# A change to a kernel

A Trainium2 kernel in raw Bass. Each change is traced through the code before it is run; then its result is given, and at the end why.

## The kernel

This version passes the check below. Parts that the changes do not touch are left out, as marked.

~~~python
from contextlib import ExitStack
import concourse.bass as bass
import numpy as np
from concourse import mybir
P = 128
TILES_A_GROUP = 2
GROUPS_A_STEP = 4
GROUPS_A_SET = 104
SETS = 8
BLOCK = 3
NODES_A_BUCKET = 256
def weight_columns(d, a, ed, sh1, sh2, e, h1, h2, out):
    k = d // P
    return {
        "wd": (P, (k, a)), "wt": (P, (P // ed * a,)), "bt": (P, (a,)), "bt_part": (P, (3,)), "wf_node": (a, (a,)), "wf_time": (a, (a,)), "wu": (a + 1, (d,)),
        "w1": (P, (k, sh1)), "we1": (P, (e, k, h1)), "w2": (P, (k, sh2)), "w3": (P, (out,)), "we2": (P, (e, h2)),
        "we3": (P, (e // 2, out)), "b3": (9 * (e + 1), (out,)), "b3_part": (9 * (e + 1), (3,)), "spread": (9 * (e + 1), (e // 2, P)), "wg": (P, (k, e)), "bg": (P, (e,)),
        "b_d": (a, (1,)), "b_f": (a, (1,)), "b_1": (P, (k,)), "b_2": (P, (1,)), "b_e1": (P, (e,)), "b_e2": (P, (e // 2,)),
    }
def gnn_ffn(nc, x, src_e, src_g, attr, weights, dims, out):
    f32r, f16, u16 = mybir.dt.float32r, mybir.dt.float16, mybir.dt.uint16
    f32, bf16, i32 = mybir.dt.float32, mybir.dt.bfloat16, mybir.dt.int32
    ALU, ACT, AX = mybir.AluOpType, mybir.ActivationFunctionType, mybir.AxisListType
    N, D = x.shape
    D, A, ED, SH1, SH2, E_, H1, H2, OUT = dims
    NT = -(-N // P)
    ET = src_e.shape[1]
    GT, GS, GP = TILES_A_GROUP, GROUPS_A_STEP, GROUPS_A_SET
    G = GT * P
    NGR = ET // GT
    TS = GT * GS
    NS = ET // TS
    SPS = GP // GS
    assert NGR == SETS * GP and NS == SETS * SPS
    HB = NODES_A_BUCKET // P
    NB = -(-NT // HB)
    SH = NODES_A_BUCKET.bit_length() - 1
    RG = (G + NB * (BLOCK - 1)) // BLOCK
    assert RG <= P and NB < P
    SETS_OF_PART = (3, 3, 2)
    SETS_OF_SORT = (1, 2, 2, 2, 1)
    NPARTS, NSORTS = len(SETS_OF_PART), len(SETS_OF_SORT)
    set_cuts = [sum(SETS_OF_PART[:k]) for k in range(NPARTS + 1)]
    sort_cuts = [sum(SETS_OF_SORT[:k]) for k in range(NSORTS + 1)]
    parts = [(set_cuts[k] * SPS, set_cuts[k + 1] * SPS) for k in range(NPARTS)]
    part_of = [k for k, (s0, s1) in enumerate(parts) for _ in range(s0, s1)]
    ng = [(s1 - s0) * GS for s0, s1 in parts]
    CH, CL, CR = 256, 2, 2
    CSH = CH.bit_length() - 1
    loads = [-(-(n * RG // CH + NB) // CL) for n in ng]
    n_ch = [n * CL for n in loads]
    offs_at = [sum(n_ch[:k]) for k in range(NPARTS)]
    ONE, MID, LOW, LO, PW = A, A + 1, 2 * A + 1, 3 * A + 1, 3 * A + 2
    ROW = BLOCK * PW
    SW = A + 1
    BW = HB * SW
    Z = 32
    ENDS = CH // Z
    TN = 4
    NG = -(-NT // TN)
    K = D // P
    assert (A, D, H1, H2, E_, SH1, SH2, OUT) == (64, 256, 128, 64, 4, 256, 128, 256)
    EPS = 1e-5
    BIG = float(1 << 17)
    nt = [min(TN, NT - TN * g) for g in range(NG)]
    rows = [[min(P, N - (TN * g + t) * P) for t in range(nt[g])] for g in range(NG)]
    tables = [nc.dram_tensor(f"table{k}", (n * CH, ROW), bf16, kind="Internal").ap() for k, n in enumerate(n_ch)]
    fused_dram = nc.dram_tensor("fused_node", (NG * A, TN * P), f32, kind="Internal").ap()
    x_ln = nc.dram_tensor("x_ln", (NG * P, TN * D), f32, kind="Internal").ap()
    with ExitStack() as ctx:
        def sb(name, shape, dt):
            return ctx.enter_context(nc.sbuf_tensor(name, shape, dt))
        def sem(name):
            return ctx.enter_context(nc.semaphore(name))
        NATTR, NPAY, NROWS, NTB, NSLOT, NXA = 3, 2, 7, 4, 3, 3
# ... lines 76 to 105 left out
        w_all = sb("w_all", list(weights.shape), f32)
        views, at, starts = {}, 0, {}
        for name, (used, shape) in weight_columns(*dims).items():
            free = int(np.prod(shape))
            v = w_all[0:used, at:at + free]
            starts[name] = at
            at += free
            if len(shape) > 1:
                names = "abc"[:len(shape)]
                v = v.rearrange(f"p ({' '.join(names)}) -> p {' '.join(names)}", **dict(zip(names[1:], shape[1:])))
            views[name] = v
# ... lines 117 to 126 left out
        HIGH_BITS = -(1 << 12)
        we3 = views["we3"]
        b3, b3_part = views["b3"], views["b3_part"]
        S = 9 * (E_ + 1)
# ... lines 131 to 145 left out
        big_col = sb("big_col", [P, 1], f32)
        end_col = sb("end_col", [P, 1], f32)
        first_rank = sb("first_rank", [P, E_], f32)
        SUMS = (NB + 1) * BW
        sums_all = sb("sums", [P, max(SUMS, Z * ROW // 2)], f32)
        sums = sums_all[:, 0:SUMS]
        offs = sb("offs", [1, sum(n_ch)], i32)
        load_rows = sb("load_rows", [1, sum(loads)], i32)
        tot_i = sb("tot_i", [1, 1], i32)
        last_load = sb("last_load", [1, 1], f32)
        ARENA = 32640
        arena = sb("arena", [P, ARENA], f32)
        top = [0]
        def carve(shape, dt, partitions=P):
            free = int(np.prod(shape))
            words = free if dt in (f32, i32) else (free + 1) // 2
            a = arena[0:partitions, top[0]:top[0] + words]
            top[0] += words
            assert top[0] <= ARENA, top[0]
            if dt != f32:
                a = a.bitcast(dt)[:, 0:free]
            if len(shape) == 1:
                return a
            names = "abcd"[:len(shape)]
            return a.rearrange(f"p ({' '.join(names)}) -> p {' '.join(names)}",
                               **dict(zip(names[1:], shape[1:])))
        hi = carve([ET], bf16)
        lo = carve([ET], bf16)
        codes = carve([NGR, GT, 2], f16)
        keys = carve([G, SETS], u16, GP)
        idx_key = carve([G], f32, GP)
        NGM, NCM = max(ng), max(n_ch)
        cnt_i = carve([NGM], i32)
        n_blocks = carve([NGM], f32)
        blocks_to = carve([NGM], f32)
        zeros_row = carve([NGM], f32)
        place = cnt_i.bitcast(f32)
        begin = [carve([n, 2], f16) for n in ng]
        hop = [carve([n, 2], bf16) for n in ng]
        col_i = carve([2], i32)
        col_f = carve([6], f32)
        iota_end = carve([ENDS], f32)
        zero_f = carve([ENDS], f32)
        zero_v = carve([ENDS], f32)
        zero_idx = [carve([ENDS], i32) for _ in range(NPARTS)]
        iota_chunk = carve([max(NCM, BLOCK * P)], f32)
        started = carve([NCM], bf16)
        SM = max(SETS_OF_SORT)
        sort_u = [carve([G * SM], u16, GP) for _ in range(2)]
        sort_f = [carve([G * SM], f32, GP) for _ in range(2)]
        sort_t = [carve([G * SM], f32, GP) for _ in range(2)]
        sort_zero = zeros_row[0:GP, 0:G]
        attr_in = [carve([2, P], f32) for _ in range(NATTR)]
        pay = [carve([TS, PW], f32) for _ in range(NPAY)]
        TC = CL * CR * BLOCK
        iota_16 = carve([BLOCK * P], f16)
        slot_hot = [carve([TS, BLOCK * P], f16) for _ in range(NSLOT)]
        begun = [carve([GS, P], f16) for _ in range(NSLOT)]
        dest = [carve([GS], i32) for _ in range(3)]
        row_buf = [carve([BLOCK, PW], bf16) for _ in range(NROWS)]
        tab_lo = [carve([TC, 2], f16) for _ in range(2)]
        shared_from = top[0]
        tab = [carve([CL, CR, ROW], bf16) for _ in range(NTB)]
        hot = [carve([TC, NODES_A_BUCKET], f16), w_all[:, w1_at:w1_end].bitcast(f16).rearrange("p (t c) -> p t c", c=NODES_A_BUCKET)]
        loop_from = top[0]
        top[0] = shared_from
        W1_PIECES = 8
        b3_high = carve([OUT], bf16, S)
        b3_mid = carve([OUT], bf16, S)
        b3_rest = carve([OUT], f32, S)
        b3_sum = carve([OUT], f32, S)
        w1_top = carve([(w1_end - w1_at) // W1_PIECES], f32)
        top[0] = shared_from
        src_i = carve([ET], i32)
        src_j = carve([ET], i32)
        in_bucket = [carve([NGM, GT], bf16) for _ in range(2)]
        assert top[0] <= loop_from
        idx_i = carve([G], i32, GP)
        bt_high = carve([A], bf16)
        bt_mid = carve([A], bf16)
        bt_rest = carve([A], f32)
        bt_sum = carve([A], f32)
        srcg_i = carve([G, SETS], i32, GP)
        used_0 = top[0]
        top[0] = loop_from
        xa = [carve([D], f32) for _ in range(NXA)]
        xn_a = carve([D], f32)
        xs_a = carve([D], f32)
        xt_a = carve([K, P], f32)
        nf_a = carve([P], f32, A)
        fused_a = [carve([P], f32, A) for _ in range(2)]
        stat_a = carve([6], f32)
        mv_a = [carve([2], f32) for _ in range(2)]
        sd_a = carve([1], f32)
        rs_a = [carve([1], f32) for _ in range(2)]
        rs_one = [carve([1], f32) for _ in range(2)]
        shift_a = [carve([1], f32) for _ in range(2)]
        used_1 = top[0]
        top[0] = 0
        cnt = carve([TN], f32)
        rcnt = carve([TN], f32)
        ntf = carve([TN, A], f32)
        ntf_t = carve([TN * P], f32, A)
        fused_in = [carve([TN * P], f32, A) for _ in range(2)]
        pre = carve([TN * P], f32, A)
        fused = carve([TN * P], f32, A + 1)
        xs = [carve([TN, D], f32) for _ in range(2)]
        x1 = [carve([TN, D], f32) for _ in range(2)]
        xn = carve([TN, D], f32)
        stat = carve([TN, 6], f32)
        mv = carve([TN, 2], f32)
        var_eps = carve([TN], f32)
        minus_half = carve([TN], f32)
        rs = carve([TN], f32)
        yt = carve([K, TN * P], f32)
        yt_top = carve([K, TN * P], f32)
        h1 = carve([K, TN * P], f32)
        h2 = carve([TN * P], f32)
        e1 = carve([E_, TN * P], f32)
        e2r = carve([2, TN * P], f32)
        e2 = carve([2, TN * P], f32)
        lg = carve([TN, E_], f32)
        gm = carve([TN], f32)
        ge = carve([TN, E_], f32)
        sel1 = carve([TN, E_], f32)
        sel2 = carve([TN, E_], f32)
        sc = carve([TN, E_], f32)
        m1 = carve([TN], f32)
        m2 = carve([TN], f32)
        mt = carve([TN], f32)
        wa = carve([TN], f32)
        wb = carve([TN], f32)
        w4 = carve([TN, E_], f32)
        w4_high = carve([TN, E_], bf16)
        w4_rest = carve([TN, E_], f32)
        w4_mid = carve([TN, E_], bf16)
        w5 = carve([TN, 3, 3, E_ + 1], f32)
        w5_t = carve([TN * P], bf16, S)
        o = [carve([TN, D], f32) for _ in range(2)]
        assert max(used_0, used_1, top[0]) <= ARENA, (used_0, used_1, top[0])
        moved = ctx.enter_context(nc.psum_tensor("moved", [P, 4 * 512], f32))
        bank = [moved[:, 512 * i:512 * (i + 1)] for i in range(4)] + [ctx.enter_context(nc.psum_tensor(f"bank{i}", [P, 512], f32)) for i in range(4, 8)]
        def b3d(a, n, m):
            return a.unsqueeze(2).to_broadcast([a.shape[0], n, m])
        def b3r(a, n, m):
            return a.unsqueeze(1).to_broadcast([a.shape[0], n, m])
        def pairs(a, n):
            return a.rearrange("p (c u) -> p c u", u=2).unsqueeze(1).to_broadcast([P, n, a.shape[1] // 2, 2])
        def each_pair(a, n):
            return a.unsqueeze(2).to_broadcast([P, a.shape[1], n // 2, 2])
        def in_pairs(a):
            return a.rearrange("p t (c u) -> p t c u", u=2)
        zsrc = sums_all[:].bitcast(bf16)
        idx_f = iota_chunk[0:GP, 0:G]
        SIZE = {name: i + 1 for i, name in enumerate((
            "cnt", "halved", "n_blocks", "blocks_to", "rows_i", "chunks_i", "rows_f", "chunks", "first", "row0", "place", "begin", "placed", "hop_f", "hop0", "hop1",
            "units_i", "units_f", "end", "unit0", "zero_f", "zero_v", "zero_idx", "started", "offs", "total", "half", "half_f", "load_rows"))}
        SIZE_PS = {name: i + 1 for i, name in enumerate(("begin", "hop", "offs"))}
        def size_no(k, name):
            return k * len(SIZE) + SIZE[name]
        def size_ps_no(k, name):
            return k * len(SIZE_PS) + SIZE_PS[name]
        STAGES = []
        for k in range(1, G.bit_length()):
            STAGES.append((1 << (k - 1), True))
            STAGES += [(1 << d, False) for d in range(k - 2, -1, -1)]
        NST = len(STAGES)
        MIDDLE = ("split", "runs", "blocks", "places")
        SORT_STEPS = 2 * NST + len(MIDDLE) + 1
        def middle_ops(b):
            n = SETS_OF_SORT[b]
            return (2, 3 + n, 4, 4 + n)
        def sort_ops(b):
            return 4 * NST + sum(middle_ops(b)) + 1
        def sort_no(b):
            return sum(sort_ops(q) for q in range(b))
        sort_windows = [None, (1, 20), (29, 72), (81, 124), (133, 174)]
        assert all(w is None or w[1] % 2 == 0 and w[1] + 2 * SETS_OF_SORT[b] < sort_cuts[b] * SPS for b, w in enumerate(sort_windows))
        sort_at, code_at = {}, {}
        for b in range(1, NSORTS):
            s0, s1 = sort_windows[b]
            for i in range(SORT_STEPS):
                sort_at.setdefault(s0 + i * (s1 - s0) // SORT_STEPS, []).append((b, i))
            for q in range(SETS_OF_SORT[b]):
                code_at[s1 + 1 + 2 * q] = (b, q)
        def code_no(b, q):
            return sort_cuts[b] + q + 1
        node_at = {}
        NODE_STEPS = {"load": 0, "stats": 1, "root": 2, "inverse": 3, "normed": 4, "keep_x": 5, "transposes": 5, "evacuate": 5, "down": 6, "down_relu": 6, "fuse": 7, "keep": 7, "store": 8}
        for a in range(NT):
            for name, k in NODE_STEPS.items():
                node_at.setdefault(1 + 2 * a + k, []).append((a, name))
        bucket_at, sizes_at, ends_at = {}, {}, {}
        at = 2
        for k in range(1, NPARTS):
            for b in range(NB):
                bucket_at.setdefault(at + b // 2, []).append((k, b))
            at += -(-NB // 2) + 1
            sizes_at[at] = k
            at += 1
        for k in range(1, NPARTS):
            for r in range(ENDS):
                ends_at[at] = (k, r)
                at += 1
        assert at < parts[0][1]
        b3_at = 4
        w1_pieces_at = {6 + 2 * c: c for c in range(W1_PIECES)}
        sum_first = [sum(loads[:k]) for k in range(NPARTS)]
        N_LOADS = sum(loads)
        LAST = NPARTS - 1
        turn_at = {}
        for k in range(LAST):
            start, stop = parts[k + 1][0] + 4, parts[k + 1][1] + 1
            n_turns = loads[k] + 2
            for i in range(n_turns):
                turn_at.setdefault(start + i * (stop - start) // n_turns, []).append((k, i - 1))
        last_turns = [(LAST, n) for n in range(-1, loads[LAST] + 1)]
        n_steps = max(NS + 2, max(node_at) + 1)
        ZB, SB, MB = 4, (5, 6), 7
        moved8 = moved[:].rearrange("p (s c) -> p s c", c=256)
        z = bank[ZB][:, :].rearrange("p (t a) -> p t a", a=A)
        dest_ps = bank[MB][:, 400:400 + GS]
        def part_of_pay(s, c0, n):
            return pay[s % NPAY][:, :, c0:c0 + n]
        def upper(s, c0, n):
            return pay[s % NPAY].bitcast(bf16)[:, :, 2 * c0 + 1:2 * (c0 + n):2]
        def scattered(n):
            return 16 * (n // NROWS + 1)
        def sum_bank(t, c):
            return bank[SB[t % 2]][:, c * BW:(c + 1) * BW]
        def bucket_tiles(k):
            return hi[:, parts[k][0] * TS:parts[k][1] * TS]
        BX, BO, BH, BS, BG = (0, 1), (2, 3), (4, 5), 6, 7
        U = {name: i for i, name in enumerate(("h1_0", "h1_1", "e1_0", "e1_1", "h2", "e1_2", "e2_0", "e1_3", "e2_1"))}
        TOP, WEIGH = 15, 9
        def hid_no(g, name):
            return 9 * g + U[name] + 1
        def half(i, t):
            return bank[i[t // 2]][:, (t % 2) * D:(t % 2 + 1) * D]
        def full_tiles(g):
            return sum(r == P for r in rows[g])
        def landed(g, per_group):
            return sum(per_group(q) for q in range(g % 2, g + 1, 2)) * 16
        def x_dmas(g):
            return (full_tiles(g) > 0) + (full_tiles(g) < nt[g])
        def turn_loads(k, n):
            if n == -1:
                return range(min(NTB - 1, loads[k]))
            return range(n + NTB - 1, min(n + NTB, loads[k]))
        def sync_program(e):
            e.dma_start(src_i, src_e).then_inc(s_src, 16)
            e.dma_start(srcg_i, src_g).then_inc(s_src_g, 16)
            e.dma_start(w_all[:], weights).then_inc(s_w, 16)
            def load_attr(n):
                if n >= NATTR:
                    e.wait_ge(s_z, n - NATTR + 1)
                e.dma_start(attr_in[n % NATTR], attr[:, n, :, :]).then_inc(s_attr[n % NATTR], 16)
            row_reg = e.alloc_register("row")
            def load_table(k, n):
                t = sum_first[k] + n
                if n == 0:
                    e.wait_ge(s_size, size_no(k, "load_rows"))
                if t >= NTB:
                    e.wait_ge(s_sum_ps, CL * (t - NTB + 1))
                if n == 0:
                    for g in range(parts[k][1] * GS - NROWS, parts[k][1] * GS):
                        e.wait_ge(s_scatter[g % NROWS], scattered(g))
                e.reg_load(row_reg, load_rows[0:1, t:t + 1])
                row = e.snap(row_reg, min_val=0, max_val=(loads[k] - 1) * CL * CH)
                e.dma_start(tab[t % NTB], tables[k][bass.ds(row, CL * CH), :].rearrange("(c p r) w -> p c r w", p=P, r=CR)).then_inc(s_table[t % NTB], 16)
            for n in range(NATTR):
                load_attr(n)
            for step in range(n_steps):
                for k, n in turn_at.get(step, []):
                    for m in turn_loads(k, n):
                        load_table(k, m)
                if step and step + NATTR - 1 < NS:
                    load_attr(step + NATTR - 1)
                for a, name in node_at.get(step, []):
                    g, t = a // TN, a % TN
                    if name == "load":
                        if a >= NXA:
                            e.wait_ge(s_xs_a, a - NXA + 1)
                        else:
                            e.wait_ge(s_lo_all, 1)
                            e.wait_ge(s_bias, 7)
                            e.wait_ge(s_keys, 2)
                        e.dma_start(xa[a % NXA][0:rows[g][t], :], x[a * P:a * P + rows[g][t], :]).then_inc(s_x[a % NXA], 16)
                    if name == "keep_x":
                        e.wait_ge(s_xs_a, a + 1)
                        e.dma_start(x_ln[g * P:(g + 1) * P, t * D:(t + 1) * D], xs_a).then_inc(s_xln[a % 2], 16)
                    if name == "store":
                        e.wait_ge(s_fused_a, a + 1)
                        e.dma_start(fused_dram[g * A:(g + 1) * A, t * P:(t + 1) * P], fused_a[a % 2]).then_inc(s_fused_out[a % 2], 16)
            for k, n in last_turns:
                for m in turn_loads(k, n):
                    load_table(k, m)
            def load_xs(g):
                if g >= 2:
                    e.wait_ge(s_x1, landed_x1(g - 2))
                e.dma_start(xs[g % 2][:, 0:nt[g], :].rearrange("p t d -> p (t d)"), x_ln[g * P:(g + 1) * P, 0:nt[g] * D]).then_inc(s_xln_in[g % 2], 16)
                if g >= 2:
                    e.wait_ge(s_pre, g - 1)
                e.dma_start(fused_in[g % 2][:, 0:nt[g] * P], fused_dram[g * A:(g + 1) * A, 0:nt[g] * P]).then_inc(s_fused_in[g % 2], 16)
            def landed_x1(g):
                return 2 * (g + 1)
            e.wait_ge(s_added, N_LOADS * CL)
            for a in range(NT - 2, NT):
                e.wait_ge(s_xln[a % 2], 16 * (a // 2 + 1))
                e.wait_ge(s_fused_out[a % 2], 16 * (a // 2 + 1))
            load_xs(0)
            for i in range(NG + 1):
                if i + 1 < NG:
                    load_xs(i + 1)
                if i:
                    g = i - 1
                    full, r0 = full_tiles(g), g * TN * P
                    e.wait_ge(s_o, g + 1)
                    if full:
                        e.dma_start(out[r0:r0 + full * P, :].rearrange("(t p) d -> p t d", p=P), o[g % 2][:, 0:full, :]).then_inc(s_out[g % 2], 16)
                    if full < nt[g]:
                        e.dma_start(out[r0 + full * P:N, :], o[g % 2][0:rows[g][-1], full, :]).then_inc(s_out[g % 2], 16)
            for g in range(max(0, NG - 2), NG):
                e.wait_ge(s_out[g % 2], landed(g, x_dmas))
        def tensor_program(e):
            def count_bucket(k, b):
                i = k * NB + b
                e.wait_ge(s_in_bucket, i + 1)
                if b == 0 and k:
                    e.wait_ge(s_size, size_no(k - 1, "load_rows"))
                for j in range(GT):
                    mm = e.matmul(bank[SB[0]][:, 0:ng[k]], pick_bucket[:, P - 1 - b:2 * P - 1 - b], in_bucket[i % 2][:, 0:ng[k], j], start=b == 0 and j == 0, stop=b == NB - 1 and j == GT - 1)
                mm.then_inc(s_bucket_ps, 1)
            def sizes(k):
                ps = bank[SB[0]]
                e.wait_ge(s_size, size_no(k, "chunks"))
                e.matmul(ps[:, 500:501], below[:], col_f[:, 1:2], start=True, stop=True)
                e.matmul(ps[:, 0:ng[k]], below[:], n_blocks[:, 0:ng[k]], start=True, stop=True).then_inc(s_size_ps, 1)
                e.wait_ge(s_size, size_no(k, "placed"))
                e.matmul(ps[:, 0:ng[k]], step_back[:], place[:, 0:ng[k]], start=True, stop=True).then_inc(s_size_ps, 1)
                e.wait_ge(s_size, size_no(k, "started"))
                e.matmul(ps[0:1, 500:501], end_col[:], col_f[:, 2:3], start=True, stop=True)
                e.matmul(ps[0:1, 0:n_ch[k]], ones_bf[0:NB + 1, 0:1], started[0:NB + 1, 0:n_ch[k]], start=True, stop=True).then_inc(s_size_ps, 1)
            def turn_codes(b, q):
                e.wait_ge(s_sort, sort_no(b + 1))
                n = SETS_OF_SORT[b]
                code = sort_t[0][:, 0:G * n].rearrange("p (i s) -> p i s", s=n)
                for j in range(GT):
                    mm = e.transpose(bank[MB][:, j * GP:(j + 1) * GP], code[:, j * P:(j + 1) * P, q], ident[0:GP, 0:GP])
                mm.then_inc(s_code_ps, 1)
            def features(s):
                e.wait_ge(s_attr[s % NATTR], 16 * (s // NATTR + 1))
                if s:
                    e.wait_ge(s_low, s)
                e.matmul(z, ones_bf[:], b3r(bias_bf[:], TS, A), start=True, stop=False, skip_group_check=True)
                for q in range(2):
                    mm = e.matmul(bank[ZB][:, q * 256:(q + 1) * 256], attr_in[s % NATTR][:, q, :], wt, start=False, stop=True, skip_group_check=True)
                mm.then_inc(s_z, 1)
            def move(s, a):
                n = GS * s + a
                if a == 0:
                    e.wait_ge(s_low, s + 1)
                    e.wait_ge(s_lo, s + 1)
                    e.wait_ge(s_slot, s + 1)
                if n >= 2:
                    e.wait_ge(s_rows, n - 1)
                for h in range(BLOCK):
                    for j in range(GT):
                        t = GT * a + j
                        mm = e.matmul(moved8[:, 4 * (n % 2) + h, 0:PW], slot_hot[s % NSLOT][:, t, h * P:(h + 1) * P], upper(s, 0, PW)[:, t, :], start=j == 0, stop=j == GT - 1)
                mm.then_inc(s_moved, 1)
            def take_off(s, c0):
                return e.matmul(z, minus_ident[:], upper(s, c0, A), start=False, stop=True, skip_group_check=True)
            def find_rows(s):
                k = part_of[s]
                if s == parts[k][0]:
                    e.wait_ge(s_size, size_no(k, "hop1"))
                e.wait_ge(s_begun, s + 1)
                for a in range(GS):
                    for h in range(2):
                        mm = e.matmul(dest_ps[:, a:a + 1], begun[s % NSLOT][:, a, :], hop[k][:, GS * (s - parts[k][0]) + a, h:h + 1], start=h == 0, stop=h == 1)
                mm.then_inc(s_dest_ps, 1)
            def add_up(k, n, c):
                t = sum_first[k] + n
                if c == 0:
                    e.wait_ge(s_hot, t + 1)
                if t >= 2:
                    e.wait_ge(s_added, CL * (t - 1))
                else:
                    e.wait_ge(s_size, size_no(LAST, "load_rows"))
                ps = sum_bank(t, c)
                for v in range(HB):
                    for i in range(CR * BLOCK):
                        one_hot = hot[t % 2][:, c * CR * BLOCK + i, v * P:(v + 1) * P]
                        r, c0 = i // BLOCK, i % BLOCK * PW
                        for at, w in ((0, SW), (MID, A), (LOW, A)):
                            mm = e.matmul(ps[:, v * SW:v * SW + w], one_hot, tab[t % NTB][:, c, r, c0 + at:c0 + at + w], start=i == 0 and at == 0, stop=i == CR * BLOCK - 1 and at == LOW, skip_group_check=True)
                mm.then_inc(s_sum_ps, 1)
            e.wait_ge(s_const, 1)
            for b in range(NB):
                count_bucket(0, b)
            sizes(0)
            e.wait_ge(s_w, 16)
            e.wait_ge(s_bias, 7)
            features(0)
# ... lines 551 to 553 left out
            for step in range(n_steps):
# ... lines 555 to 599 left out
                for k, b in bucket_at.get(step, []):
                    count_bucket(k, b)
                if step in sizes_at:
                    sizes(sizes_at[step])
                for k, n, c in chunks[2:]:
                    add_up(k, n, c)
# ... lines 606 to 611 left out
            def layer1(g, name, weight):
# ... lines 613 to 617 left out
                for i, (k, a, b) in enumerate(terms):
                    if name == "h1_0":
                        if i == 0:
                            e.wait_ge(s_yt_high, K * (g + 1))
                            e.wait_ge(s_yt_low, K * (g + 1))
                    mm = e.matmul(bank[BH[(u - 1) % 2]][:, 0:w], weight(a, k), yt_halves[b][:, k, 0:w], start=i == 0, stop=i == len(terms) - 1)
                mm.then_inc(s_hid_ps, 1)
            def expert2(g, q):
                w = nt[g] * P
                u = hid_no(g, f"e2_{q}")
                e.wait_ge(s_hid, max(u - 2, hid_no(g, f"e1_{2 * q + 1}")))
                for i in range(2):
                    mm = e.matmul(bank[BH[(u - 1) % 2]][i * H2:(i + 1) * H2, 0:w], we2[:, 2 * q + i, :], e1[:, 2 * q + i, 0:w], start=True, stop=True)
                mm.then_inc(s_hid_ps, 1)
            def final(g, lhs, rhs, first, done):
                for t in range(nt[g]):
                    mm = e.matmul(half(BO, t), lhs[:, t * P:(t + 1) * P], rhs, start=first and t % 2 == 0, stop=done, skip_group_check=True)
                return mm
            e.wait_ge(s_fused_one, 1)
# ... lines 637 to 707 left out
        def vector_program(e):
            def sizes(k):
                ps, n, m = bank[SB[0]], ng[k], n_ch[k]
                done = [size_no(k, "cnt") - 1]
                def sized(ins):
                    done[0] += 1
                    return ins.then_inc(s_size, 1)
                def after():
                    e.wait_ge(s_size, done[0])
# ... lines 717 to 751 left out
                e.wait_ge(s_size, size_no(k, "units_f"))
                sized(e.scalar_tensor_tensor(col_f[:, 5:6], col_f[:, 2:3], float(ENDS), col_f[:, 0:1], ALU.mult, ALU.add))
                after()
                sized(e.tensor_scalar(zero_f, iota_end, col_f[:, 5:6], None, ALU.add))
                after()
                sized(e.tensor_scalar(zero_v, zero_f, 1.0 / ENDS, col_f[:, 4:5], ALU.mult, ALU.is_ge))
                after()
                sized(e.scalar_tensor_tensor(zero_idx[k], zero_v, 8.0 * BIG, zero_f, ALU.mult, ALU.add))
# ... lines 760 to 767 left out
                after()
                sized(e.tensor_scalar(load_rows[0:1, sum_first[k]:sum_first[k] + loads[k]], iota_chunk[0:1, 0:loads[k]], last_load[:], float(CL * CH), ALU.min, ALU.mult))
                assert done[0] == size_no(k, "load_rows")
            def count_bucket(k, b):
                i = k * NB + b
                if i >= 2:
                    e.wait_ge(s_bucket_ps, i - 1)
                h = bucket_tiles(k)
                e.tensor_scalar(in_bucket[i % 2][:, 0:ng[k], :].rearrange("p g j -> p (g j)"), h, float(b), None, ALU.is_equal).then_inc(s_in_bucket, 1)
            sorted_ops = [0]
            def op(ins):
                sorted_ops[0] += 1
                return ins.then_inc(s_sort, 1)
            def after_op():
                e.wait_ge(s_sort, sorted_ops[0])
            def exchange(stage, old, new, n):
# ... lines 784 to 794 left out
                after_op()
                op(e.tensor_tensor(small, a, b, ALU.min))
                op(e.tensor_tensor(large, a, b, ALU.max))
            def sort_step(b, i):
                n = SETS_OF_SORT[b]
                m = G * n
                def flat(t):
                    return t[:, 0:m]
                def v(t):
                    return t[:, 0:m].rearrange("p (i s) -> p i s", s=n)
# ... lines 805 to 816 left out
                elif i == NST + 1:
# ... lines 818 to 824 left out
                    for q in range(n):
                        op(e.tensor_tensor_scan(v(f[1])[:, :, q], v(t[1])[:, :, q], sort_zero, 0.0, ALU.max, ALU.add))
                elif i == NST + 2:
                    after_op()
# ... lines 829 to 849 left out
                else:
                    after_op()
                    op(e.tensor_tensor(v(t[0]), v(f[NST % 2]), b3d(idx_key, G, n), ALU.subtract))
                    assert sorted_ops[0] == sort_no(b + 1)
            regs = [e.alloc_register(f"column{i}") for i in range(CL)]
            def make_hot(k, n):
                t = sum_first[k] + n
                two = t % 2
                e.wait_ge(s_table[t % NTB], 16 * (t // NTB + 1))
                if t >= 2:
                    e.wait_ge(s_hot, t - 1)
                lo_of = tab[t % NTB].rearrange("p c r (h w) -> p (c r) h w", h=BLOCK)[:, :, :, LO]
                e.tensor_copy(tab_lo[two].rearrange("p (c h) u -> p c h u", h=BLOCK), lo_of.unsqueeze(3).to_broadcast([P, CL * CR, BLOCK, 2])).then_inc(s_tab_lo, 1)
                e.wait_ge(s_tab_lo, t + 1)
                if t >= 2:
                    e.wait_ge(s_sum_ps, CL * (t - 1))
                e.tensor_tensor(in_pairs(hot[two]), pairs(iota_16[:, 0:NODES_A_BUCKET], TC), each_pair(tab_lo[two], NODES_A_BUCKET), ALU.is_equal).then_inc(s_hot, 1)
            def add_in(k, n):
                t = sum_first[k] + n
                if n == 0:
                    e.wait_ge(s_size, size_no(k, "load_rows"))
                    e.wait_ge(s_zero_ends, 16 * ENDS * NPARTS)
                for c in range(CL):
                    e.wait_ge(s_sum_ps, CL * t + c + 1)
# ... lines 874 to 881 left out
            def turn(k, n):
                if n >= 1:
                    add_in(k, n - 1)
                if n + 1 < loads[k]:
                    make_hot(k, n + 1)
# ... lines 887 to 936 left out
            def one_hots(s):
# ... lines 938 to 945 left out
                k = part_of[s]
                if s == parts[k][0]:
                    e.wait_ge(s_size, size_no(k, "begin"))
                if s >= NSLOT:
                    e.wait_ge(s_dest_ps, s - NSLOT + 1)
                begin4 = begin[k][:, GS * (s - parts[k][0]):GS * (s - parts[k][0] + 1), :]
                e.tensor_tensor(in_pairs(begun[s % NSLOT]), pairs(iota_16[:, 0:P], GS), each_pair(begin4, P), ALU.is_ge).then_inc(s_begun, 1)
            one_hots(0)
            for step in range(n_steps):
# ... lines 955 to 983 left out
                for k, b in bucket_at.get(step, []):
                    count_bucket(k, b)
                if step in sizes_at:
                    sizes(sizes_at[step])
                if step == b3_at:
                    e.wait_ge(s_lo_all, 1)
# ... lines 990 to 1014 left out
            def mean(g):
                n = nt[g]
                s3 = sums[:, g * TN * SW:(g * TN + n) * SW].rearrange("p (t c) -> p t c", c=SW)
                if g:
                    e.wait_ge(s_mean, 3 * g)
                e.tensor_scalar(cnt[:, 0:n], s3[:, :, ONE], 1.0, None, ALU.max).then_inc(s_mean, 1)
                e.wait_ge(s_mean, 3 * g + 1)
                e.reciprocal(rcnt[:, 0:n], cnt[:, 0:n]).then_inc(s_mean, 1)
                e.wait_ge(s_mean, 3 * g + 2)
                if g:
                    e.wait_ge(s_ntf_ps, g)
                e.tensor_tensor(ntf[:, 0:n, :], s3[:, :, 0:A], b3d(rcnt[:, 0:n], n, A), ALU.mult).then_inc(s_mean, 1)
# ... lines 1027 to 1033 left out
            for i in range(NG + 1):
# ... lines 1035 to 1076 left out
                if light:
# ... lines 1078 to 1083 left out
                    for t in range(0, n, 2):
                        m = min(2, n - t)
                        e.tensor_tensor(xq[:, t:t + m, :].rearrange("p t d -> p (t d)"), xs[g % 2][:, t:t + m, :].rearrange("p t d -> p (t d)"),
                                        bank[BX[t // 2]][:, 0:m * D], ALU.add).then_inc(s_x1, 1)
# ... lines 1088 to 1131 left out
                if light:
# ... lines 1133 to 1140 left out
                    e.wait_ge(s_logits, g + 1)
                    e.tensor_reduce(gm[:, 0:n], sc[:, 0:n, :], AX.X, ALU.max).then_inc(s_gm, 1)
                    e.wait_ge(s_gm, 2 * g + 1)
                    e.tensor_tensor(lg[:, 0:n, :], sc[:, 0:n, :], b3d(gm[:, 0:n], n, E_), ALU.subtract).then_inc(s_gm, 1)
# ... lines 1145 to 1152 left out
                    for m, sel in ((m1, sel1), (m2, sel2)):
                        e.tensor_reduce(m[:, 0:n], v(ge), AX.X, ALU.max).then_inc(s_top, 1)
                        e.wait_ge(s_top, z + 1)
                        e.tensor_tensor(v(sc), v(ge), c(m), ALU.is_equal).then_inc(s_top, 1)
                        e.wait_ge(s_top, z + 2)
                        e.tensor_tensor(v(sc), v(sc), b3r(first_rank[:], n, E_), ALU.mult).then_inc(s_top, 1)
                        e.wait_ge(s_top, z + 3)
                        e.tensor_reduce(mt[:, 0:n], v(sc), AX.X, ALU.max).then_inc(s_top, 1)
                        e.wait_ge(s_top, z + 4)
                        e.tensor_tensor(v(sel), v(sc), c(mt), ALU.is_equal).then_inc(s_top, 1)
# ... lines 1163 to 1169 left out
                if heavy:
# ... lines 1171 to 1174 left out
                    for t in range(0, n, 2):
                        m = min(2, n - t)
                        ins = e.tensor_tensor(o[h % 2][:, t:t + m, :].rearrange("p t d -> p (t d)"), x1[h % 2][:, t:t + m, :].rearrange("p t d -> p (t d)"),
                                              bank[BO[t // 2]][:, 0:m * D], ALU.add)
                    ins.then_inc(s_o, 1)
        def scalar_program(e):
            def relu_z(s, c0):
                return e.activation(part_of_pay(s, c0, A), z, ACT.Relu)
            def keep_rows(n):
                e.wait_ge(s_moved, n + 1)
                if n >= NROWS:
                    e.wait_ge(s_scatter[n % NROWS], scattered(n - NROWS))
                e.activation(row_buf[n % NROWS], moved8[:, 4 * (n % 2):4 * (n % 2) + 3, 0:PW], ACT.Copy).then_inc(s_rows, 1)
            def keep_codes(b, q):
                q += sort_cuts[b]
                e.wait_ge(s_code_ps, q + 1)
                for j in range(GT):
                    ins = e.activation(codes[:, q * GP:(q + 1) * GP, j, :], b3d(bank[MB][:, j * GP:(j + 1) * GP], GP, 2), ACT.Copy)
                ins.then_inc(s_codes, 1)
            def keep_dest(s):
                e.wait_ge(s_dest_ps, s + 1)
                if s >= 3:
                    for n in range(GS * (s - 3), GS * (s - 2)):
                        e.wait_ge(s_scatter[n % NROWS], scattered(n))
                e.activation(dest[s % 3], dest_ps, ACT.Identity, bias=iota_col[:, 0:1]).then_inc(s_dest, 1)
# ... lines 1200 to 1202 left out
            def relu_high(s):
                e.wait_ge(s_z, s + 1)
                if s >= NPAY:
                    e.wait_ge(s_moved, GS * (s - NPAY + 1))
                relu_z(s, 0).then_inc(s_high, 1)
                e.activation(pay[s % NPAY][:, :, LO], lo[:, s * TS:(s + 1) * TS], ACT.Copy).then_inc(s_lo, 1)
# ... lines 1209 to 1261 left out
            def relu(g, name, out_sb, bias):
                u = hid_no(g, name)
                e.wait_ge(s_hid_ps, u)
                e.activation(out_sb[:, 0:nt[g] * P], bank[BH[(u - 1) % 2]][:, 0:nt[g] * P], ACT.Relu, bias=bias).then_inc(s_hid, 1)
# ... lines 1266 to 1321 left out
        def gpsimd_program(e):
            e.iota(iota_row[:], pattern=[[1, P]], base=0, channel_multiplier=0, allow_small_or_imprecise_dtypes=True)
            e.iota(iota_col[:], pattern=[[0, 1]], base=0, channel_multiplier=1, allow_small_or_imprecise_dtypes=True)
            e.iota(first_rank[:], pattern=[[-1, E_]], base=E_, channel_multiplier=0, allow_small_or_imprecise_dtypes=True)
            e.iota(iota_end, pattern=[[1, ENDS]], base=0, channel_multiplier=0, allow_small_or_imprecise_dtypes=True)
            e.iota(iota_chunk, pattern=[[1, iota_chunk.shape[1]]], base=0, channel_multiplier=0, allow_small_or_imprecise_dtypes=True).then_inc(s_iota, 1)
            e.wait_ge(s_iota, 1)
# ... lines 1329 to 1335 left out
            def zero_ends(k, r):
                zrows = tables[k].rearrange("(n r) c -> n (r c)", r=Z)
                e.wait_ge(s_size, size_no(k, "zero_idx"))
                e.indirect_dma_start(out=zrows, out_offset=bass.IndirectOffsetOnAxis(ap=zero_idx[k][0:NB + 1, r:r + 1], axis=0),
                                     in_=zsrc[0:NB + 1, 0:Z * ROW], in_offset=None, bounds_check=n_ch[k] * CH // Z - 1, oob_is_err=False).then_inc(s_zero_ends, 16)
            for r in range(ENDS):
                zero_ends(0, r)
            for step in range(n_steps):
                if 0 <= step - 1 < NS:
                    s = step - 1
                    k = part_of[s]
                    if s == parts[k][0]:
                        e.wait_ge(s_zero_ends, 16 * ENDS * (k + 1))
                    e.wait_ge(s_dest, s + 1)
                    for a in range(GS):
                        n = GS * s + a
                        e.wait_ge(s_rows, n + 1)
                        e.indirect_dma_start(out=tables[k], out_offset=bass.IndirectOffsetOnAxis(ap=dest[s % 3][:, a:a + 1], axis=0),
                                             in_=row_buf[n % NROWS].rearrange("p h w -> p (h w)"), in_offset=None, bounds_check=n_ch[k] * CH - 1, oob_is_err=False).then_inc(s_scatter[n % NROWS], 16)
                if step in ends_at:
                    zero_ends(*ends_at[step])
            e.wait_ge(s_minus_half, 1)
            for g in range(NG):
# ... lines 1359 to 1365 left out
            def _(e):
                sync_program(e)
            @block.tensor
            def _(e):
                tensor_program(e)
            @block.vector
            def _(e):
                vector_program(e)
            @block.scalar
            def _(e):
                scalar_program(e)
            @block.gpsimd
            def _(e):
                gpsimd_program(e)
def kernel(**inputs):
    import concourse.bacc as bacc
    from concourse.bass_utils import run_bass_kernel_spmd
    a = {k: np.asarray(v) for k, v in inputs.items()}
    n, d = a["x"].shape
    edges, ed = a["edge_attr_32"].shape
    node_tiles = -(-n // P)
    group = TILES_A_GROUP * P
    total = SETS * GROUPS_A_SET * group
    assert n < node_tiles * P and edges <= total
    src = np.full((total,), node_tiles * P - 1, np.int32)
    src[:edges] = a["src"]
# ... lines 1392 to 1396 left out
    def by_partition(w):
        return w.reshape(-1, P, w.shape[-1]).transpose(1, 0, 2)
# ... lines 1399 to 1404 left out
    spread = (part_j == 0)[:, None, None] & (expert[:, None, None] == (np.arange(e // 2)[:, None] * 2 + np.arange(P) // h2))
    wt = np.zeros((quad, ed, quad, len(a[g + "b_time"])), np.float32)
    for q in range(quad):
        wt[q, :, q, :] = a[g + "W_time"].T
    bt = np.zeros((P, len(a[g + "b_time"])), np.float32)
    bt[:3] = a[g + "b_time"]
    parts = {
        "wd": by_partition(a[g + "W_down"].T), "wt": wt.reshape(P, -1), "bt": bt, "bt_part": np.eye(P)[:, :3],
        "wf_node": a[g + "W_fusion"].T[:len(a[g + "b_down"])], "wf_time": a[g + "W_fusion"].T[len(a[g + "b_down"]):],
        "wu": np.vstack([a[g + "W_up"].T, a[g + "b_up"][None]]),
        "w1": by_partition(a[f + "sW1"]), "w2": by_partition(a[f + "sW2"]), "w3": a[f + "sW3"],
        "we1": ew1.reshape(e, -1, P, h1).transpose(2, 0, 1, 3), "we2": ew2.transpose(1, 0, 2),
        "we3": ew3.reshape(e // 2, 2 * h2, -1).transpose(1, 0, 2), "b3": np.tile(np.vstack([a[f + "eb3"], a[f + "sb3"][None]]), (9, 1)), "b3_part": b3_part, "spread": spread,
# ... lines 1418 to 1421 left out
    }
    dims = (d, len(a[g + "b_down"]), ed, a[f + "sW1"].shape[1], a[f + "sW2"].shape[1], e, h1, h2, ew3.shape[2])
    columns = weight_columns(*dims)
    weights = np.zeros((P, sum(int(np.prod(shape)) for _, shape in columns.values())), np.float32)
    at = 0
    for name, (used, shape) in columns.items():
        free = int(np.prod(shape))
        weights[:used, at:at + free] = parts[name].reshape(used, free)
        at += free
    given = [("x", a["x"]), ("src_e", src.reshape(-1, P).T), ("src_g", src.reshape(SETS, GROUPS_A_SET, group).transpose(1, 2, 0)), ("attr", attr), ("weights", weights)]
    nc = bacc.Bacc("TRN2", target_bir_lowering=False, num_devices=1)
    arrays, args = {}, []
    for name, v in given:
        v = np.ascontiguousarray(v)
        arrays[f"in_{name}"] = v
        args.append(nc.dram_tensor(f"in_{name}", v.shape, mybir.dt.from_np(v.dtype), kind="ExternalInput").ap())
    args.append(nc.dram_tensor("out_rows", (n, d), mybir.dt.float32, kind="ExternalOutput").ap())
# ... lines 1439 to 1441 left out
~~~

## The check

Each version is built for the chip and then run in the instruction-level simulator with its race detector on. The run must end, and the outputs must be finite and agree with the reference within bounds. A version can fail by a data race, a semaphore race, a deadlock, NaN or inf, wrong values, a read of memory that it has not written, or a refusal by the build. The simulator fills memory that was never written with NaN and refuses most reads of bytes that still belong to an earlier tile.

## Change 1, to the kernel above

~~~diff
--- before.py
+++ after.py
@@ -343,11 +343,12 @@
             at += -(-NB // 2) + 1
             sizes_at[at] = k
             at += 1
-        for k in range(1, NPARTS):
+        assert at < parts[0][1]
+        for step, k in sizes_at.items():
+            first, last = max(step + 1, parts[k - 1][0]), parts[k][0] - 1
             for r in range(ENDS):
-                ends_at[at] = (k, r)
-                at += 1
-        assert at < parts[0][1]
+                ends_at[first + r * (last - first) // ENDS] = (k, r)
+        assert len(ends_at) == ENDS * (NPARTS - 1)
         b3_at = 4
         w1_pieces_at = {6 + 2 * c: c for c in range(W1_PIECES)}
         sum_first = [sum(loads[:k]) for k in range(NPARTS)]
~~~

### Trace

1. The diff has one hunk, in the schedule tables.
   - The removed loop put all 16 `(k, r)` pairs for k = 1, 2 at consecutive steps after the last `sizes_at` entry.
   - The assert `at < parts[0][1]` stays, but now runs before any ends are placed.
   - The new loop spreads eight entries per part from `first` to `last`, and a count assert is added.
   - Touched through `ends_at`: the GpSimd issue time of `zero_ends(k, r)`, which reads `zsrc` (that is, `sums_all`) and `zero_idx[k]`, writes `tables[k]` and increments `s_zero_ends`. No buffer, shape or bank changes.

2. Constants. `SPS` = 104 // 4 = 26 and `NS` = 208. `SETS_OF_PART` (3, 3, 2) gives parts (0, 78), (78, 156), (156, 208). `ENDS` = 256 // 32 = 8.
   - N is not printed. The old assert needs 2 + 2·(ceil(NB/2) + 2) + 16 < 78, so ceil(NB/2) is below 28 and both `sizes_at` steps lie below 62.

3. The new steps by hand.
   - For k = 1, `first` is the step after its sizes and `last` = 77. With NB = 40 as an example, `sizes_at` is {23: 1, 45: 2}, and the steps are 24, 30, 37, 43, 50, 57, 63, 70.
   - For k = 2, `first` = max(46, 78) = 78 and `last` = 155. The steps 78 + r·77 // 8 are 78, 87, 97, 106, 116, 126, 135, 145. These do not depend on NB.
   - No key repeats, so `len(ends_at)` = 16 and the assert holds.

4. Are the operands ready? `zero_ends` waits `e.wait_ge(s_size, size_no(k, "zero_idx"))`. The sizes of part 2 come on Vector before step 62, well before GpSimd step 78. `zero_idx` is carved before `shared_from`, outside the overlay. Nothing fails here.

5. Is the table's zeroing awaited before the scatters of its part? At step 79 GpSimd has s = 78 and waits `16 * ENDS * (k + 1)` = 256. By then 17 DMAs have been issued, because `zero_ends(2, 0)` went out at the end of step 78.
   - The Trainium skill states that a DMA's 16 engines finish independently, so increments of one DMA can fill a count meant for another on a shared semaphore. On that basis the 256 could be made up partly from the part-2 DMA.
   - The old schedule had all 24 issued before this same wait, so the exposure shrinks from eight foreign DMAs to one. How the detector treats it is not settled by the printed lines. It stays a possible, not a certain, fault.
   - At step 157 the wait is 384, with all 24 issued; that one is exact.

6. Who else waits on `s_zero_ends`? Vector does, in `add_in`: `if n == 0:` ... `e.wait_ge(s_zero_ends, 16 * ENDS * NPARTS)`, that is 384, the total of all three parts. It guards `sums`, which shares bytes with `zsrc`. Does this wait come before the last `zero_ends` can be issued?

7. Time of the first `add_in`. For k = 0, `start` = 78 + 4 = 82, `stop` = 157, `n_turns` = `loads[0]` + 2.
   - With NB = 40: RG = 336 // 3 = 112, 312·112 // 256 + 40 = 176, `loads[0]` = 88, `n_turns` = 90.
   - `turn(0, 1)` is i = 2, at step 82 + 150 // 90 = 83, and it calls `add_in(0, 0)`. For any NB, `loads[0]` is at least 52, so the step is at most 84.
   - At GpSimd step 84 only 17 zero DMAs have been issued, giving 272 of the 384.

8. Can GpSimd reach step 145 while Vector is held near step 83? At each step it does `e.wait_ge(s_dest, s + 1)`; at step 145, s = 144, so 145 is needed.
   - `s_dest` comes from Scalar's `keep_dest(s)`, which waits `s_dest_ps` ≥ s + 1.
   - That comes from `find_rows(s)`, which waits `s_begun` ≥ s + 1.
   - `s_begun` is incremented only in Vector's `one_hots(s)`.
   - Only `one_hots(0)` is printed outside the step loop. The calls within it are left out, but three slots and `e.wait_ge(s_dest_ps, s - NSLOT + 1)` tie it to the step pipeline.
   - Vector, in order, sits in the wait for 384 with `one_hots(144)` still some sixty steps later in its stream.

9. The ring is therefore closed: Vector waits for `zero_ends(2, 7)`, GpSimd waits for `s_dest`, Scalar for `s_dest_ps`, Tensor for `s_begun`, and that waits on Vector. Under the old table, all 24 zero DMAs were issued by step 61 at NB = 40, and always before 78, so the wait could be met.

10. Weighing. The doubt about the wait at step 79 stays a possible, not a certain, fault, and more foreign DMAs were issued before that wait under the old table. The ring between `add_in(0, 0)` and the part-2 `zero_ends` follows on every schedule. The forecast is that the kernel stops with its engines waiting on each other around step 84.

Verdict before the run: it deadlocks (chance of passing: 3 in 100).

### Result

The version deadlocked.

~~~text
DeadlockException: Deadlock detected!
simulate(): machine quiescent with 6 timeline(s) still parked — deadlock:
  Core 0: DVE waits for PL, PL waits for ACT, ACT waits for PE, PE waits for DVE.
  Core 0: DVE is stuck at I-40183 (EventSemaphore, just before kernel.py:879): s_zero_ends (Sem103) is 272 and must be >= 384. PL I-61787 (DMACopy, kernel.py:1340) would add 16, but comes 32 instructions after I-61727, where PL is stuck; 6 more instructions would add to it.
  Core 0: PL is stuck at I-61727 (RegisterMove, just before kernel.py:1354): s_rows (Sem159) is 334 and must be >= 335. ACT I-54930 (Activation, kernel.py:1188) would add 1, but comes 2 instructions after I-54927, where ACT is stuck; 497 more instructions would add to it.
  Core 0: ACT is stuck at I-54927 (Activation, kernel.py:1183): s_less_mid (Sem151) is 84 and must be >= 85. PE I-8833 (Matmult, kernel.py:519) would add 1, but comes 37 instructions after I-8795, where PE is stuck; 123 more instructions would add to it.
  Core 0: PE is stuck at I-8795 (EventSemaphore, just before kernel.py:543): s_hot (Sem163) is 2 and must be >= 3. DVE I-40206 (TensorTensor, kernel.py:867) would add 1, but comes 10 instructions after I-40183, where DVE is stuck; 261 more instructions would add to it.
  Core 0: SP is stuck at I-531 (TensorLoad, kernel.py:414): s_sum_ps (Sem164) is 4 and must be >= 6. PE I-8831 (Matmult, kernel.py:543) would add 1, but comes 36 instructions after I-8795, where PE is stuck; 523 more instructions would add to it.
~~~

## Trying a fix

Steps 6 to 9 found this fault: DVE holds `s_zero_ends` at 272 of 384. The printed ring closes through PL on `s_rows`, ACT on `s_less_mid` and PE on `s_hot`, not `s_dest`. All 24 zero DMAs must precede the first `add_in`, because `sums` and `zsrc` share bytes.

~~~diff
--- before.py
+++ after.py
@@ -345,6 +345,6 @@
             at += 1
         assert at < parts[0][1]
-        for step, k in sizes_at.items():
-            first, last = max(step + 1, parts[k - 1][0]), parts[k][0] - 1
+        for (step, k), last in zip(sizes_at.items(), [*sizes_at][1:] + [parts[0][1] - 1]):
+            first = step + 1
             for r in range(ENDS):
                 ends_at[first + r * (last - first) // ENDS] = (k, r)
~~~

Each part's ends stay spread, now up to the next sizes step, and the last part's up to step 77. With NB = 40 they run from 24 to 42 and from 46 to 73, before the first `add_in` near 83. All 24 DMAs are again issued before the wait for 256, so it sees the passing version's mix. The risk is a small NB: below 13 the first window is under eight steps, keys repeat and the count assert refuses. Chance of passing: 90 in 100.

The patched version passed the check.

The pass confirms that the ring is gone; the patched version was not run on a chip. It cures the fault and keeps the spacing and the count assert. It gives up part of the change: at NB = 40 part 1's range ends before step 45 instead of 77, and part 2's no longer reaches into steps 78 to 155. The wait for 256 still has eight part-2 DMAs issued before it, as in the original. No other printed place needs mending.

## Why change 1 failed

The rule is that a wait for a total is met only if the last increment can be issued without work that lies behind the wait. It follows from the code's waits and in-order engine programs. Before the change, consecutive steps followed by `assert at < parts[0][1]` protected it. A chip would hang too (not run); the Trainium skill's page on debugging hangs lists unsatisfiable semaphore waits as a cause.

The trace in hindsight. The forecast was right. Steps 6 to 8 decided it: the wait for the total of all parts, the first `add_in` near step 83, and the count reached by then. The schedule numbers in steps 2, 3 and 7 recount correctly.

Step 9's links are not where the engines stopped: "GpSimd waits for `s_dest`, Scalar for `s_dest_ps`, Tensor for `s_begun`". The message names other semaphores for these three engines. Step 8 rested on left-out `one_hots` calls.

Step 5's shared-count doubt is not settled. The original and the patched version have it more widely: all 24 DMAs are issued before the wait for 256, so eight foreign ones. Both passed the simulator, and neither was run on a chip.

To carry over. When DMA issue is moved later in a step schedule, find every wait on its semaphore, also those for the total over all parts, and check for each one that the last increment it needs can be issued without any work that lies behind that wait.
